# A change to a kernel

A Trainium2 kernel in Tile. Each change is traced through the code before it is run; then its result is given, and at the end why.

## The inputs

The reference program's inputs, by name, type and shape:

~~~text
L0_attn_x: float32 [16, 256, 256]
L0_attn_wq_codes: float32 [256, 2048]
L0_attn_wq_scales: float32 [8, 2048]
L0_attn_bq: float32 [2048]
L0_attn_wk_codes: float32 [256, 2048]
L0_attn_wk_scales: float32 [8, 2048]
L0_attn_bk: float32 [2048]
L0_attn_wv_codes: float32 [256, 2048]
L0_attn_wv_scales: float32 [8, 2048]
L0_attn_bv: float32 [2048]
L0_attn_wo_codes: float32 [2048, 256]
L0_attn_wo_scales: float32 [64, 256]
L0_attn_bo: float32 [256]
L0_ffn_gate_weight: float32 [64, 256]
L0_ffn_Wg: float32 [64, 176, 256]
L0_ffn_Wu: float32 [64, 176, 256]
L0_ffn_Wd: float32 [64, 256, 176]
L0_ffn_Sg: float32 [352, 256]
L0_ffn_Su: float32 [352, 256]
L0_ffn_Sd: float32 [256, 352]
~~~

## The kernel

This version passes the check below. Parts that the changes do not touch are left out, as marked.

~~~python
import math
from contextlib import ExitStack
import concourse.bass as bass
import concourse.tile as tile
from concourse import mybir
from concourse._compat import with_exitstack
from concourse.masks import make_identity, make_upper_triangular
F32 = mybir.dt.float32
F32R = mybir.dt.float32r
I32 = mybir.dt.int32
U32 = mybir.dt.uint32
AF = mybir.ActivationFunctionType
ALU = mybir.AluOpType
AX = mybir.AxisListType
PSUM = bass.MemoryType.PSUM
P = 128
B, S, D = 16, 256, 256
NH, HD = 16, 128
FEAT = NH * HD
T = B * S
NC = T // P
DC = D // P
QB = 32
HPG = 4
NPC = NH // HPG
E, M, CAP, K = 64, 176, 96, 6
NG, TG, GS = 8, 3, 8
MH = M // 2
MS = 352
# ... lines 30 to 32 left out
EG = 4
CG = 4
MS_CH = [(0, 128), (128, 128), (256, 96)]
RW = D + 16
ME, MW = D + 1, D + 1 + K
EWB = 5
NY = 3
SG0 = NC // CG // 2
# ... lines 41 to 43 left out
def block_kernel(ctx, tc, x, wq, sq, wk, sk, wv, sv, wo, so, bqk, bv, bo, gateT, wg, wu, wd, sgT, suT, sdT, out):
    nc = tc.nc
    x_v = x.rearrange("(c p) d -> p c d", p=P)
    out_v = out.rearrange("(c p) d -> p c d", p=P)
    dram = ctx.enter_context(tc.tile_pool(name="dram", bufs=1, space=bass.MemoryType.DRAM))
    h_d = dram.tile([T, D], F32, name="h_d")
    hT_d = dram.tile([P, NC // CG, DC, CG * P], F32, name="hT_d")
    ovT_d = dram.tile([E, T], F32, name="ovT_d")
    buf_d = dram.tile([E * CAP, RW], F32, name="buf_d")
    y_ds = [dram.tile([T + CAP, D], F32, name=f"y{i}_d") for i in range(NY)]
    keep = ctx.enter_context(tc.tile_pool(name="keep", bufs=1))
    xs = keep.tile([P, NC, D], F32, name="xs")
    lastt = keep.tile([P, E], F32, name="lastt")
    ident = keep.tile([P, P], F32, name="ident")
    eps_t = keep.tile([P, 1], F32, name="eps_t")
    nc.vector.memset(eps_t, EPS)
    make_identity(nc, ident)
    def layer_stats(pool, src, n, tag):
        st = pool.tile([P, n, 6], F32, tag=f"{tag}st", name=f"{tag}st")
        mv = pool.tile([P, n, 2], F32, tag=f"{tag}mv", name=f"{tag}mv")
        for c in range(n):
            nc.vector.bn_stats(st[:, c, :], src[:, c, :])
            nc.vector.bn_aggr(mv[:, c, :], st[:, c, :])
        sd = pool.tile([P, n], F32, tag=f"{tag}sd", name=f"{tag}sd")
        rs = pool.tile([P, n], F32, tag=f"{tag}rs", name=f"{tag}rs")
        nc.scalar.activation(sd, mv[:, :, 1], AF.Sqrt, bias=eps_t)
        nc.vector.reciprocal(rs, sd)
        return mv, rs
# ... lines 72 to 101 stand in the diff
        nc.gpsimd.iota(empty[:, D : D + 1].bitcast(I32), [[0, 1]], base=T, channel_multiplier=1)
        nc.gpsimd.memset(empty[:, ME : ME + K], -1.0)
        for c in range(0, 4, 2):
            nc.sync.dma_start(xs[:, c : c + 2, :], x_v[:, c : c + 2, :])
        bqk_t = cp.tile([P, NH, 2], F32, name="bqk_t")
        nc.sync.dma_start(bqk_t, bqk)
        bv_t = cp.tile([P, NH], F32, name="bv_t")
        nc.sync.dma_start(bv_t, bv)
        FW = HPG * HD
        wqs, wks, wvs, wos = [], [], [], []
        if split:
            bits = cp.tile([P, FW], I32, name="bits")
            nc.vector.memset(bits, 0)
        def load_piece(w, codes, scale_rows, f, nm):
            c = wk2.tile([P, f], F32, tag="codes", name=f"c{nm}") if split else w
            nc.sync.dma_start(c, codes)
            s = wk2.tile([P, f], F32, tag="scale", name=f"s{nm}")
# ... lines 119 to 131 left out
        def load_wo(j):
            w = wp.tile([P, HPG, D], wt, tag=f"wo{j}", name=f"wo{j}")
            for k in range(HPG):
                h = j * HPG + k
                load_piece(
                    w[:, k, :], wo[h * P : (h + 1) * P, :],
                    so[h * (P // QB) : (h + 1) * (P // QB), :], D, f"wo{h}",
                )
            wos.append(w)
        for j in range(NPC):
            load_w(wq, sq, wqs, "wq", j)
            load_w(wk, sk, wks, "wk", j)
            load_w(wv, sv, wvs, "wv", j)
        for c in range(4, NC, 4):
            nc.sync.dma_start(xs[:, c : c + 4, :], x_v[:, c : c + 4, :])
# ... lines 147 to 156 stand in the diff
            for i, sv_ in enumerate((sq, sk, sv, so)):
                nc.sync.dma_start(sc_bits[:, i, :].bitcast(F32), sv_.rearrange("a b -> (a b)").rearrange("(p f) -> p f", p=P))
        def parts_of(pool, shape, tag, name, bufs):
            if not split:
                return [pool.tile(shape, F32, tag=tag, name=name, bufs=bufs)]
            return [pool.tile(shape, F32R, tag=f"{tag}{i}", name=f"{name}_{i}", bufs=bufs) for i in range(2)]
        def clear_slots():
            with tc.issue_after(marks[-1].ins):
                nc.vector.memset(empty[:, 0:D], 0.0)
            nc.sync.dma_start(buf_d.rearrange("(e c) d -> c e d", c=CAP), empty.unsqueeze(1).to_broadcast([CAP, E, RW]))
        def clear_sums(i):
            with tc.issue_after(marks[-1].ins):
                nc.vector.memset(zero, 0.0)
            r0 = 0 if i else SG0 * CG * P
            n = (T - r0) // P
            nc.sync.dma_start(
                y_ds[i][r0:T].rearrange("(p r) d -> p r d", p=P), zero.unsqueeze(1).to_broadcast([P, n, D])
            )
            nc.sync.dma_start(y_ds[i][T : T + CAP], zero[0:CAP, 0:D])
        stats = {}
        def in_stats(c0, n):
            mv, rs = layer_stats(cp, xs[:, c0 : c0 + n, :], n, f"in{c0}")
            for c in range(n):
                stats[c0 + c] = (mv[:, c, 0:1], rs[:, c : c + 1])
        xnT = {}
        def norm_in(b):
            xn = at.tile([P, 2, D], F32, tag="xn", name=f"xn{b}")
# ... lines 184 to 190 stand in the diff
            xnT[b] = parts_of(at, [P, DC, S], "xnT", f"xnT{b}", 2)
            nc.scalar.copy(xnT[b][0], pt)
            if split:
                nc.vector.tensor_tensor(xnT[b][1], pt, xnT[b][0].bitcast(F32), ALU.subtract)
        vs = {}
# ... lines 196 to 202 stand in the diff
                    pv, lhsT=x[:, dc, c * P : (c + 1) * P], rhs=wvs[j][:, dc, :],
                    start=i == 0, stop=i == len(terms) - 1,
                )
            nc.scalar.copy(vs[b, j][:, c, :], pv)
        qks, pexp, pT, oT = {}, {}, {}, {}
        marks = []
        def project_qk(b, h):
            j, o = h // HPG, (h % HPG) * HD
            pq = ps.tile([P, 2, S], F32, tag="qk", name=f"pq{b}_{h}")
            for m, w in enumerate((wqs[j], wks[j])):
                terms = [(x, dc) for dc in range(DC) for x in xnT[b]]
                for i, (x, dc) in enumerate(terms):
                    nc.tensor.matmul(
                        pq[:, m, :], lhsT=w[:, dc, o : o + HD], rhs=x[:, dc, :],
# ... lines 217 to 221 left out
        def scores(b, h):
# ... lines 223 to 236 left out
            rs = at.tile([P, 2], F32, tag="rsum", name=f"rsum{b}_{h}")
# ... lines 238 to 241 left out
        def turn(b, h):
            pe = pexp.pop((b, h))
            pt = ps.tile([P, 2, S], F32, tag="pt", name=f"pt{b}_{h}", bufs=1)
# ... lines 245 to 248 left out
            nc.scalar.copy(pT[b, h], pt)
        def weigh(b, h):
            if h == 0:
                oT[b] = parts_of(at, [P, NH, S], "oT", f"oT{b}", 1)
            t = pT.pop((b, h))
            v, o = vs[b, h // HPG], (h % HPG) * HD
            po = ps.tile([P, S], F32, tag="o", name=f"po{b}_{h}", bufs=1)
            for kc in range(2):
                nc.tensor.matmul(po, lhsT=v[:, kc, o : o + HD], rhs=t[:, kc, :], start=kc == 0, stop=kc == 1)
            nc.vector.tensor_scalar_add(oT[b][0][:, h, :], po, bv_t[:, h : h + 1])
            if split:
                nc.vector.scalar_tensor_tensor(
                    oT[b][1][:, h, :], po, bv_t[:, h : h + 1], oT[b][0][:, h, :].bitcast(F32), ALU.add, ALU.subtract
                )
        att = {}
# ... lines 264 to 273 stand in the diff
                        pp, lhsT=x[:, h, c * P : (c + 1) * P], rhs=wos[h // HPG][:, h % HPG, :],
                        start=i == 0, stop=i == len(terms) - 1,
# ... lines 276 to 288 stand in the diff
                bounds_check=T - 1, oob_is_err=False,
            )
            hls.append(hl)
        hls = []
        def put_last():
# ... lines 294 to 445 stand in the diff
            f2 = cp.tile([P, 2], F32, name="f2")
            nc.vector.tensor_reduce(f2[:, 0:1], bits, AX.X, ALU.max)
# ... lines 448 to 454 stand in the diff
            flag = keep.tile([1, 1], I32, name="flag")
            nc.vector.tensor_scalar_min(flag, ff, 1.0)
            return flag
        flag = None
        in_stats(0, 4)
        norm_in(0)
        for c in range(2):
            project_v(0, 0, c)
        steps = [(b, h) for b in range(B) for h in range(NH)]
        n = len(steps)
        routing = []
        for i in range(n + 4):
            if i < n:
                b, h = steps[i]
                if i == 8:
                    in_stats(4, NC - 4)
# ... lines 471 to 474 left out
                if h == 10 and b + 1 < B:
# ... lines 476 to 478 left out
                scores(*steps[i - 1])
            if i < n and i % 2 == 0 and i + HPG < n:
                bb, hh = steps[i + HPG]
                project_v(bb, hh // HPG, (i % HPG) // 2)
            if 2 <= i <= n + 1:
                turn(*steps[i - 2])
# ... lines 485 to 492 stand in the diff
                routing.pop(0)
            if split and i == 48:
                flag = find_bits()
        for r in routing:
# ... lines 497 to 513 stand in the diff
        ol = cp.tile([E, D], F32, name="ol")
        sg_t = cp.tile([P, DC, MS], F32, name="sg_t")
        nc.sync.dma_start(sg_t, sgT.rearrange("(c p) m -> p c m", p=P))
        su_t = cp.tile([P, DC, MS], F32, name="su_t")
        nc.sync.dma_start(su_t, suT.rearrange("(c p) m -> p c m", p=P))
# ... lines 519 to 552 stand in the diff
            w_u = ewp.tile([P, EG, DC, M], F32, tag="wu", name=f"wu{g}")
            nc.sync.dma_start(w_u, wu[:, g * EG : (g + 1) * EG])
# ... lines 555 to 598 stand in the diff
            nc.vector.tensor_copy(acts[e], pt)
# ... lines 600 to 692 stand in the diff
    from concourse.bass_utils import run_bass_kernel_spmd
    a = {k: np.asarray(v) for k, v in inputs.items()}
    A, F = "L0_attn_", "L0_ffn_"
    def experts_in(w):
        return w.reshape(E, M, DC, P).transpose(3, 0, 2, 1)
    arrays = {
        "x": a[A + "x"].reshape(T, D),
        "wq": a[A + "wq_codes"], "sq": a[A + "wq_scales"],
        "wk": a[A + "wk_codes"], "sk": a[A + "wk_scales"],
        "wv": a[A + "wv_codes"], "sv": a[A + "wv_scales"],
        "wo": a[A + "wo_codes"], "so": a[A + "wo_scales"],
        "bqk": np.stack([a[A + "bq"].reshape(NH, HD).T, a[A + "bk"].reshape(NH, HD).T], axis=2),
# ... lines 705 to 714 left out
    args = [
        nc.dram_tensor(k, v.shape, mybir.dt.from_np(v.dtype), kind="ExternalInput").ap() for k, v in arrays.items()
    ]
    args.append(nc.dram_tensor("out", (T, D), F32, kind="ExternalOutput").ap())
# ... lines 719 to 722 left out
~~~

## The check

Each version is built for the chip and then run in the instruction-level simulator with its race detector on. The run must end, and the outputs must be finite and agree with the reference within bounds. A version can fail by a data race, a semaphore race, a deadlock, NaN or inf, wrong values, a read of memory that it has not written, or a refusal by the build. The simulator fills memory that was never written with NaN and refuses most reads of bytes that still belong to an earlier tile. Tile gives a tile its slot at its first write; tiles of one tag take their slots in the order in which the code first writes them, while other ready work may be reordered; a deadlock over slots is found when the kernel is built. The race detector takes semaphore waits and drains, with what follows from them, as order. Queue order serves between TensorE's matmuls and transposes, except in the row-tile case below; on another engine it does not order a compute instruction's write after an earlier compute instruction's read, whatever the distance. It also counts as data races, when nothing orders them, two engines on one PSUM bank and 32-partition quadrant, reads included; two matmuls from different row tiles of one tiling mode into one bank and quadrant; and two Pool instructions in which different Q7 cores both read or both write the same 16 partitions, the cores being counted from each operand's start partition. A wait on an engine's compute instruction covers its earlier compute instructions. Most reads of SBUF or PSUM bytes last written under another tensor's name are refused, padding included.

## Change 1, to the kernel above

~~~diff
--- before.py
+++ after.py
@@ -72,30 +72,34 @@
     def attention(split):
         wt = F32R if split else F32
         nm_ = "a" if split else "b"
-        ph1 = ExitStack()
+        ph1, ph0 = ExitStack(), ExitStack()
+        rc = ph0.enter_context(tc.tile_pool(name="rc" + nm_, bufs=1, side="right"))
+        psm = ph0.enter_context(tc.tile_pool(name="psm" + nm_, bufs=2, side="right", space=PSUM, reuse_waits="tile"))
         wp = ph1.enter_context(tc.tile_pool(name="wp" + nm_, bufs=1))
         cp = ph1.enter_context(tc.tile_pool(name="cp" + nm_, bufs=1))
         at = ph1.enter_context(tc.tile_pool(name="at" + nm_, bufs=2))
         ps = ph1.enter_context(tc.tile_pool(name="ps" + nm_, bufs=2, space=PSUM))
-        tri0 = cp.tile([P, P], F32, name="tri0")
+        tri0 = rc.tile([P, P], F32, name="tri0")
         make_upper_triangular(nc, tri0, diag=False)
-        tri = cp.tile([P, P], F32R, name="tri")
+        tri = rc.tile([P, P], F32R, name="tri")
         nc.vector.tensor_copy(tri, tri0)
-        ones = cp.tile([P, P], F32R, name="ones")
+        ones = rc.tile([P, P], F32R, name="ones")
         nc.vector.tensor_scalar(ones, tri0, 0.0, 1.0, ALU.mult, ALU.add)
-        iota = cp.tile([P, E], F32, name="iota")
+        iota = rc.tile([P, E], F32, name="iota")
         nc.gpsimd.iota(iota, [[1, E]], base=0, channel_multiplier=0, allow_small_or_imprecise_dtypes=True)
-        tokid = cp.tile([P, NC], F32, name="tokid")
+        base = rc.tile([P, E], F32, name="base")
+        nc.gpsimd.iota(base, [[CAP, E]], base=1, channel_multiplier=0, allow_small_or_imprecise_dtypes=True)
+        tokid = rc.tile([P, NC], F32, name="tokid")
         nc.gpsimd.iota(tokid, [[P, NC]], base=0, channel_multiplier=1, allow_small_or_imprecise_dtypes=True)
-        toki = cp.tile([P, NC], I32, name="toki")
+        toki = rc.tile([P, NC], I32, name="toki")
         nc.gpsimd.iota(toki, [[P, NC]], base=0, channel_multiplier=1)
-        far = cp.tile([P, 1], F32, name="far")
+        far = rc.tile([P, 1], F32, name="far")
         nc.gpsimd.iota(far, [[0, 1]], base=8192, channel_multiplier=8192, allow_small_or_imprecise_dtypes=True)
         nc.vector.memset(lastt, 0.0)
-        run = cp.tile([P, E], F32, name="run")
+        run = rc.tile([P, E], F32, name="run")
         nc.vector.memset(run, 0.0)
         stage = ExitStack()
-        wk2 = stage.enter_context(tc.tile_pool(name="wk2" + nm_, bufs=2))
+        wk2 = stage.enter_context(tc.tile_pool(name="wk2" + nm_, bufs=4, side="right"))
         zero = cp.tile([P, 256], F32, name="zero")
         empty = cp.tile([CAP, RW], F32, name="empty")
         nc.gpsimd.memset(empty[:, D:RW], 0.0)
@@ -147,10 +151,10 @@
         for j in range(NPC):
             load_wo(j)
         stage.close()
-        rt = ph1.enter_context(tc.tile_pool(name="rt" + nm_, bufs=1, reuse_waits="tile"))
-        bo_t = cp.tile([P, D], F32, name="bo_t")
+        rt = ph0.enter_context(tc.tile_pool(name="rt" + nm_, bufs=1, side="right", reuse_waits="tile"))
+        bo_t = rc.tile([P, D], F32, name="bo_t")
         nc.sync.dma_start(bo_t, bo.partition_broadcast(P))
-        gate_t = cp.tile([P, DC, E], F32, name="gate_t")
+        gate_t = rc.tile([P, DC, E], F32, name="gate_t")
         nc.sync.dma_start(gate_t, gateT.rearrange("(c p) e -> p c e", p=P))
         if split:
             sc_bits = cp.tile([P, 4, P], I32, name="sc_bits")
@@ -184,7 +188,7 @@
             for c in range(2):
                 mean, rstd = stats[2 * b + c]
                 nc.vector.tensor_scalar(xn[:, c, :], xs[:, 2 * b + c, :], mean, rstd, ALU.subtract, ALU.mult)
-            pt = ps.tile([P, DC, S], F32, tag="misc", name=f"xnp{b}")
+            pt = psm.tile([P, DC, S], F32, tag="misc", name=f"xnp{b}")
             for dc in range(DC):
                 for c in range(2):
                     nc.tensor.transpose(pt[:, dc, c * P : (c + 1) * P], xn[:, c, dc * P : (dc + 1) * P], ident)
@@ -196,7 +200,7 @@
         def project_v(b, j, c):
             if c == 0:
                 vs[b, j] = at.tile([P, 2, FW], F32, tag="v", name=f"v{b}_{j}", bufs=2)
-            pv = ps.tile([P, FW], F32, tag="misc", name=f"pv{b}_{j}_{c}")
+            pv = psm.tile([P, FW], F32, tag="misc", name=f"pv{b}_{j}_{c}")
             terms = [(x, dc) for dc in range(DC) for x in xnT[b]]
             for i, (x, dc) in enumerate(terms):
                 nc.tensor.matmul(
@@ -264,10 +268,10 @@
         def project_out(b):
             g = b // 2
             if b % 2 == 0:
-                att[g] = at.tile([P, CG, D], F32, tag="att", name=f"att{g}", bufs=1)
+                att[g] = rt.tile([P, CG, D], F32, tag="att", name=f"att{g}", bufs=1)
             o = oT.pop(b)
             for c in range(2):
-                pp = ps.tile([P, D], F32, tag="misc", name=f"pp{b}_{c}")
+                pp = psm.tile([P, D], F32, tag="misc", name=f"pp{b}_{c}")
                 terms = [(x, h) for h in range(NH) for x in o]
                 for i, (x, h) in enumerate(terms):
                     nc.tensor.matmul(
@@ -276,13 +280,13 @@
                     )
                 nc.vector.tensor_tensor(att[g][:, (b % 2) * 2 + c, :], pp, bo_t, ALU.add)
         def last_tokens():
-            pl = ps.tile([E, P], F32, tag="misc", name="lastp")
+            pl = psm.tile([E, P], F32, tag="misc", name="lastp")
             nc.tensor.transpose(pl, lastt, ident)
             lf = rt.tile([E, 1], F32, name="lf")
             nc.vector.tensor_reduce(lf, pl, AX.X, ALU.max)
             li = rt.tile([E, 1], I32, name="li")
             nc.vector.tensor_copy(li, lf)
-            hl = rt.tile([P, DC, CG * P], F32, tag="hT", name="hl")[0:E, 0, 0:D]
+            hl = rt.tile([E, D], F32, name="hl")
             nc.gpsimd.indirect_dma_start(
                 out=hl, out_offset=None, in_=h_d[:, :],
                 in_offset=bass.IndirectOffsetOnAxis(ap=li[:, 0:1], axis=0),
@@ -294,152 +298,158 @@
             ins = nc.gpsimd.dma_start(buf_d.rearrange("(e c) d -> e c d", c=CAP)[:, CAP - 1, 0:D], hls[0])
             tc.declare_no_dep(ins.ins, group="scatter" + nm_, reason="the scatters fill no last slot")
             tc.add_to_no_dep_group("scatter" + nm_, ins.ins)
-        def route(g):
-            c0 = g * CG
-            a = att.pop(g)
-            mv, rs = layer_stats(at, a, CG, "n2")
-            for c in range(CG):
+        def route(c0, n):
+            g, c1 = c0 // CG, c0 % CG
+            final = c0 + n == NC
+            def tile_of(*shape, dt=F32, tag, bufs=1):
+                t = rt.tile([P, CG * shape[0], *shape[1:]], dt, tag=tag, name=f"{tag}{c0}", bufs=bufs)
+                return t[:, 0 : n * shape[0]]
+            a = att[g][:, c1 : c1 + n, :]
+            mv, rs = layer_stats(rt, a, n, "n2")
+            for c in range(n):
                 nc.vector.tensor_scalar(a[:, c, :], a[:, c, :], mv[:, c, 0:1], rs[:, c : c + 1], ALU.subtract, ALU.mult)
-            x1 = xs[:, c0 : c0 + CG, :]
+            x1 = xs[:, c0 : c0 + n, :]
             nc.vector.tensor_add(x1, x1, a)
             yield
-            h = rt.tile([P, CG, RW], F32, tag="h", name=f"h{g}", bufs=2)
-            mv, rs = layer_stats(at, x1, CG, "n3")
-            for c in range(CG):
+            h = tile_of(1, RW, tag="h", bufs=2)
+            mv, rs = layer_stats(rt, x1, n, "n3")
+            for c in range(n):
                 nc.vector.tensor_scalar(h[:, c, 0:D], x1[:, c, :], mv[:, c, 0:1], rs[:, c : c + 1], ALU.subtract, ALU.mult)
-            nc.gpsimd.dma_start(h_d.rearrange("(c p) d -> p c d", p=P)[:, c0 : c0 + CG, :], h[:, :, 0:D])
-            nc.vector.tensor_copy(h[:, :, D].bitcast(I32), toki[:, c0 : c0 + CG])
+            nc.gpsimd.dma_start(h_d.rearrange("(c p) d -> p c d", p=P)[:, c0 : c0 + n, :], h[:, :, 0:D])
+            nc.vector.tensor_copy(h[:, :, D].bitcast(I32), toki[:, c0 : c0 + n])
             nc.vector.memset(h[:, :, MW + K : RW], 0.0)
             yield
-            hT = rt.tile([P, DC, CG * P], F32, tag="hT", name=f"hT{g}")
+            hT = rt.tile([P, DC, CG * P], F32, tag="hT", name=f"hT{c0}")[:, :, 0 : n * P]
             for dc in range(DC):
-                pt = ps.tile([P, CG * P], F32, tag="misc", name=f"hp{g}_{dc}")
-                for c in range(CG):
+                pt = psm.tile([P, n * P], F32, tag="misc", name=f"hp{c0}_{dc}")
+                for c in range(n):
                     nc.tensor.transpose(pt[:, c * P : (c + 1) * P], h[:, c, dc * P : (dc + 1) * P], ident)
                 nc.scalar.copy(hT[:, dc, :], pt)
-            nc.scalar.dma_start(hT_d[:, g], hT)
+            nc.scalar.dma_start(hT_d[:, g, :, c1 * P : (c1 + n) * P], hT)
             yield
-            pl = ps.tile([P, CG, E], F32, tag="misc", name=f"pl{g}")
-            for c in range(CG):
+            pl = psm.tile([P, n, E], F32, tag="misc", name=f"pl{c0}")
+            for c in range(n):
                 for dc in range(DC):
                     nc.tensor.matmul(
                         pl[:, c, :], lhsT=hT[:, dc, c * P : (c + 1) * P], rhs=gate_t[:, dc, :],
                         start=dc == 0, stop=dc == DC - 1,
                     )
-            mx = rt.tile([P, CG], F32, tag="mx", name=f"mx{g}")
+            mx = tile_of(1, tag="mx")
             nc.vector.tensor_reduce(mx, pl, AX.X, ALU.max)
-            z = rt.tile([P, CG, E], F32, tag="z", name=f"z{g}")
-            nc.vector.tensor_tensor(z, pl, mx.unsqueeze(2).to_broadcast([P, CG, E]), ALU.subtract)
-            ez = rt.tile([P, CG, E], F32, tag="ez", name=f"ez{g}")
+            z = tile_of(1, E, tag="z")
+            nc.vector.tensor_tensor(z, pl, mx.unsqueeze(2).to_broadcast([P, n, E]), ALU.subtract)
+            ez = tile_of(1, E, tag="ez")
             nc.scalar.activation(ez, z, AF.Exp)
-            zs = rt.tile([P, CG], F32, tag="zs", name=f"zs{g}")
+            zs = tile_of(1, tag="zs")
             nc.vector.tensor_reduce(zs, ez, AX.X, ALU.add)
-            zr = rt.tile([P, CG], F32, tag="zr", name=f"zr{g}")
+            zr = tile_of(1, tag="zr")
             nc.vector.reciprocal(zr, zs)
             yield
-            gm = rt.tile([P, CG, NG], F32, tag="gm", name=f"gm{g}")
+            gm = tile_of(1, NG, tag="gm")
             nc.vector.tensor_reduce(gm, z.rearrange("p c (g s) -> p c g s", s=GS), AX.X, ALU.max)
-            gv = rt.tile([P, CG, 8], F32, tag="gv", name=f"gv{g}")
-            gi = rt.tile([P, CG, 8], U32, tag="gi", name=f"gi{g}")
-            for c in range(CG):
+            gv = tile_of(1, 8, tag="gv")
+            gi = tile_of(1, 8, dt=U32, tag="gi")
+            for c in range(n):
                 nc.vector.max(gv[:, c, :], gm[:, c, :])
                 nc.vector.max_index(gi[:, c, :], gv[:, c, :], gm[:, c, :])
-            gf = rt.tile([P, CG, TG], F32, tag="gf", name=f"gf{g}")
+            gf = tile_of(1, TG, tag="gf")
             nc.vector.tensor_copy(gf, gi[:, :, 0:TG])
-            go = rt.tile([P, CG, TG, NG], F32, tag="go", name=f"go{g}")
+            go = tile_of(1, TG, NG, tag="go")
             nc.vector.tensor_tensor(
-                go, iota[:, 0:NG].unsqueeze(1).unsqueeze(1).to_broadcast([P, CG, TG, NG]),
-                gf.unsqueeze(3).to_broadcast([P, CG, TG, NG]), ALU.is_equal,
+                go, iota[:, 0:NG].unsqueeze(1).unsqueeze(1).to_broadcast([P, n, TG, NG]),
+                gf.unsqueeze(3).to_broadcast([P, n, TG, NG]), ALU.is_equal,
             )
-            gk = rt.tile([P, CG, NG], F32, tag="gk", name=f"gk{g}")
+            gk = tile_of(1, NG, tag="gk")
             nc.vector.tensor_reduce(gk, go.rearrange("p c k g -> p c g k"), AX.X, ALU.add)
-            gb = rt.tile([P, CG, NG], F32, tag="gb", name=f"gb{g}")
+            gb = tile_of(1, NG, tag="gb")
             nc.vector.tensor_scalar(gb, gk, -FLOOR, FLOOR, ALU.mult, ALU.add)
-            key = rt.tile([P, CG, E], F32, tag="key", name=f"key{g}")
+            key = tile_of(1, E, tag="key")
             key4 = key.rearrange("p c (g s) -> p (c g) s", s=GS)
             nc.vector.scalar_tensor_tensor(
                 key4, z.rearrange("p c (g s) -> p (c g) s", s=GS), FLOOR,
-                gk.rearrange("p c g -> p (c g)").unsqueeze(2).to_broadcast([P, CG * NG, GS]), ALU.max, ALU.mult,
+                gk.rearrange("p c g -> p (c g)").unsqueeze(2).to_broadcast([P, n * NG, GS]), ALU.max, ALU.mult,
             )
             nc.vector.tensor_tensor(
-                key4, key4, gb.rearrange("p c g -> p (c g)").unsqueeze(2).to_broadcast([P, CG * NG, GS]), ALU.add
+                key4, key4, gb.rearrange("p c g -> p (c g)").unsqueeze(2).to_broadcast([P, n * NG, GS]), ALU.add
             )
             yield
-            kv = rt.tile([P, CG, 8], F32, tag="kv", name=f"kv{g}")
-            ki = rt.tile([P, CG, 8], U32, tag="ki", name=f"ki{g}")
-            for c in range(CG):
+            kv = tile_of(1, 8, tag="kv")
+            ki = tile_of(1, 8, dt=U32, tag="ki")
+            for c in range(n):
                 nc.vector.max(kv[:, c, :], key[:, c, :])
                 nc.vector.max_index(ki[:, c, :], kv[:, c, :], key[:, c, :])
-            ek = rt.tile([P, CG, 8], F32, tag="ek", name=f"ek{g}")
+            ek = tile_of(1, 8, tag="ek")
             nc.scalar.activation(ek, kv, AF.Exp)
             nc.vector.tensor_tensor(
-                h[:, :, MW : MW + K], ek[:, :, 0:K], zr.unsqueeze(2).to_broadcast([P, CG, K]), ALU.mult
+                h[:, :, MW : MW + K], ek[:, :, 0:K], zr.unsqueeze(2).to_broadcast([P, n, K]), ALU.mult
             )
-            kf = rt.tile([P, CG * K], F32, tag="kf", name=f"kf{g}")
-            nc.vector.tensor_copy(kf.rearrange("p (c k) -> p c k", k=K), ki[:, :, 0:K])
             nc.vector.tensor_copy(h[:, :, ME : ME + K], ki[:, :, 0:K])
-            oh = rt.tile([P, CG * K, E], F32, tag="oh", name=f"oh{g}")
+            k2 = tile_of(2, tag="k2")
+            nc.vector.tensor_copy(k2.rearrange("p (c k) -> p c k", k=2), ki[:, :, K:8])
+            oh = tile_of(2, E, tag="oh")
             nc.vector.tensor_tensor(
-                oh, iota.unsqueeze(1).to_broadcast([P, CG * K, E]),
-                kf.unsqueeze(2).to_broadcast([P, CG * K, E]), ALU.is_equal,
+                oh, iota.unsqueeze(1).to_broadcast([P, n * 2, E]), k2.unsqueeze(2).to_broadcast([P, n * 2, E]), ALU.is_equal
             )
+            oh4 = oh.rearrange("p (c k) e -> p c k e", k=2)
+            for c in range(n):
+                nc.vector.match_replace(key[:, c, :], kv[:, c, :], key[:, c, :], 1.0)
+            mk = tile_of(1, E, dt=F32R, tag="mk")
+            mkf = mk.bitcast(F32)
+            nc.vector.scalar_tensor_tensor(mk, key, 0.5, oh4[:, :, 0, :], ALU.is_ge, ALU.subtract)
+            nc.vector.tensor_tensor(mk, mkf, oh4[:, :, 1, :], ALU.subtract)
             yield
-            mk = rt.tile([P, CG, E], F32R, tag="mk", name=f"mk{g}")
-            with nc.allow_low_precision(reason="the choices of a token differ: sums are 0 or 1"):
-                nc.vector.tensor_reduce(mk, oh.rearrange("p (c k) e -> p c e k", k=K), AX.X, ALU.add)
-            mkf = mk.bitcast(F32)
-            runs = rt.tile([P, CG + 1, E], F32R, tag="runs", name=f"runs{g}")
+            runs = rt.tile([P, CG + 1, E], F32R, tag="runs", name=f"runs{c0}")
             nc.vector.tensor_copy(runs[:, 0, :], run)
-            for c in range(CG):
+            for c in range(n):
                 nc.vector.tensor_add(runs[:, c + 1, :], runs[:, c, :].bitcast(F32), mkf[:, c, :])
                 nc.vector.scalar_tensor_tensor(
                     lastt, mkf[:, c, :], tokid[:, c0 + c : c0 + c + 1], lastt, ALU.mult, ALU.max
                 )
-            nc.vector.tensor_copy(run, runs[:, CG, :].bitcast(F32))
-            pp = ps.tile([P, CG, E], F32, tag="misc", name=f"pos{g}")
-            nc.tensor.matmul(pp, lhsT=ones, rhs=runs[:, 0:CG, :], start=True, stop=False)
+            nc.vector.tensor_copy(run, runs[:, n, :].bitcast(F32))
+            pp = psm.tile([P, n, E], F32, tag="misc", name=f"pos{c0}")
+            nc.tensor.matmul(pp, lhsT=ones, rhs=runs[:, 0:n, :], start=True, stop=False)
             nc.tensor.matmul(pp, lhsT=tri, rhs=mk, start=False, stop=True)
-            pos = rt.tile([P, CG, E], F32, tag="key", name=f"posn{g}")
+            pos = tile_of(1, E, tag="key")
             nc.scalar.copy(pos, pp)
-            if g == NC // CG - 1:
+            if final:
                 last_tokens()
             yield
-            oh4 = oh.rearrange("p (c k) e -> p c k e", k=K)
-            nc.vector.tensor_tensor(oh4, oh4, pos.unsqueeze(2).to_broadcast([P, CG, K, E]), ALU.mult)
-            pk = rt.tile([P, CG * K], F32, tag="pk", name=f"pk{g}")
-            nc.vector.tensor_reduce(pk, oh, AX.X, ALU.add)
-            pc = rt.tile([P, CG * K], F32, tag="pc", name=f"pc{g}")
-            nc.vector.tensor_scalar_min(pc, pk, float(CAP - 1))
-            sf = rt.tile([P, CG * K], F32, tag="sf", name=f"sf{g}")
-            nc.vector.scalar_tensor_tensor(sf, kf, float(CAP), pc, ALU.mult, ALU.add)
-            ov = rt.tile([P, CG * K], F32, tag="ov", name=f"ov{g}")
-            nc.vector.tensor_scalar(ov, pk, float(CAP - 1), far, ALU.is_ge, ALU.mult)
-            nc.vector.tensor_add(ov, ov, sf)
-            si = rt.tile([P, CG * K], I32, tag="si", name=f"si{g}", bufs=2)
-            nc.vector.tensor_copy(si, ov)
-            for c in range(CG):
+            low = tile_of(1, E, tag="low")
+            nc.vector.scalar_tensor_tensor(low, pos, float(CAP - 1), mkf, ALU.is_lt, ALU.mult)
+            num = tile_of(1, E, tag="z")
+            nc.vector.tensor_tensor(num, pos, base.unsqueeze(1).to_broadcast([P, n, E]), ALU.add)
+            nc.vector.tensor_tensor(num, num, low, ALU.mult)
+            sv = tile_of(1, 8, tag="sv")
+            for c in range(n):
+                nc.vector.max(sv[:, c, :], num[:, c, :])
+            ov = tile_of(1, 8, tag="ov")
+            nc.vector.tensor_scalar(ov, sv, 0.0, far, ALU.is_equal, ALU.mult)
+            si = tile_of(1, 8, dt=I32, tag="si", bufs=2)
+            nc.vector.scalar_tensor_tensor(si, ov, -1.0, sv, ALU.add, ALU.add)
+            for c in range(n):
                 for k in range(K):
                     ins = nc.gpsimd.indirect_dma_start(
                         out=buf_d[:, :],
-                        out_offset=bass.IndirectOffsetOnAxis(ap=si[:, c * K + k : c * K + k + 1], axis=0),
+                        out_offset=bass.IndirectOffsetOnAxis(ap=si[:, c, k : k + 1], axis=0),
                         in_=h[:, c, :], in_offset=None,
                         bounds_check=E * CAP - 1, oob_is_err=False,
                     )
                     tc.declare_no_dep(ins.ins, group="scatter" + nm_, reason="no two write one row within the bound")
                     tc.add_to_no_dep_group("scatter" + nm_, ins.ins)
-            if g == NC // CG - 1:
+            if final:
                 put_last()
             yield
-            wov = rt.tile([P, CG, E], F32, tag="z", name=f"wov{g}")
-            nc.vector.scalar_tensor_tensor(wov, pos, float(CAP - 1), mkf, ALU.is_ge, ALU.mult)
-            nc.vector.tensor_tensor(ez, ez, zr.unsqueeze(2).to_broadcast([P, CG, E]), ALU.mult)
+            wov = tile_of(1, E, tag="z")
+            nc.vector.tensor_tensor(wov, mkf, low, ALU.subtract)
+            nc.vector.tensor_tensor(ez, ez, zr.unsqueeze(2).to_broadcast([P, n, E]), ALU.mult)
             nc.vector.tensor_tensor(wov, wov, ez, ALU.mult)
-            pt = ps.tile([E, CG * P], F32, tag="misc", name=f"wovp{g}")
-            for c in range(CG):
+            pt = psm.tile([E, n * P], F32, tag="misc", name=f"wovp{c0}")
+            for c in range(n):
                 nc.tensor.transpose(pt[:, c * P : (c + 1) * P], wov[:, c, :], ident)
-            ovT = rt.tile([P, DC, CG * P], F32, tag="hT", name=f"ovT{g}")[0:E, 0, :]
+            yield
+            ovT = rt.tile([P, DC, CG * P], F32, tag="hT", name=f"ovT{c0}")[0:E, 0, 0 : n * P]
             nc.scalar.copy(ovT, pt)
-            nc.scalar.dma_start(ovT_d[:, c0 * P : (c0 + CG) * P], ovT)
+            nc.scalar.dma_start(ovT_d[:, c0 * P : (c0 + n) * P], ovT)
         def find_bits():
             nc.vector.tensor_scalar(bits, bits, LOW, None, ALU.bitwise_and)
             nc.vector.tensor_scalar(sc_bits, sc_bits, MANT, None, ALU.bitwise_and)
@@ -448,7 +458,7 @@
             nc.vector.tensor_reduce(f2[:, 1:2], sc_bits.rearrange("p a b -> p (a b)"), AX.X, ALU.max)
             f1 = cp.tile([P, 1], F32, name="f1")
             nc.vector.tensor_reduce(f1, f2, AX.X, ALU.max)
-            pf = ps.tile([1, P], F32, tag="misc", name="pf")
+            pf = psm.tile([1, P], F32, tag="misc", name="pf")
             nc.tensor.transpose(pf, f1, ident)
             ff = cp.tile([1, 1], F32, name="ff")
             nc.vector.tensor_reduce(ff, pf, AX.X, ALU.max)
@@ -485,8 +495,10 @@
             if i >= 4 and i % NH == 3:
                 bb = i // NH - 1
                 project_out(bb)
-                if bb % 2 == 1:
-                    routing.append(route(bb // 2))
+                if bb == B - 2:
+                    routing.append(route(2 * bb, 2))
+                elif bb % 2 == 1 and bb < B - 1:
+                    routing.append(route(2 * bb - 2, CG))
             if 3 <= i <= n + 2:
                 weigh(*steps[i - 3])
             if routing and next(routing[0], 0) == 0:
@@ -497,17 +509,16 @@
             for _ in r:
                 pass
         ph1.close()
-        return flag
-    def ffn(nm_):
-        ph2 = ExitStack()
+        return flag, route(NC - 2, 2), ph0
+    def ffn(nm_, last_route, ph0):
+        EN = mybir.EngineType
+        ph2, ph3, ph4 = ExitStack(), ExitStack(), ExitStack()
         cp = ph2.enter_context(tc.tile_pool(name="cp2" + nm_, bufs=1, reuse_waits="tile"))
         ep = ph2.enter_context(tc.tile_pool(name="ep" + nm_, bufs=2, reuse_waits="tile"))
-        ph3 = ExitStack()
         ewp = ph3.enter_context(tc.tile_pool(name="ewp" + nm_, bufs=EWB, reuse_waits="tile"))
-        xp = ph3.enter_context(tc.tile_pool(name="xp" + nm_, bufs=2, reuse_waits="tile"))
         ps = ph2.enter_context(tc.tile_pool(name="ps2" + nm_, bufs=2, space=PSUM, reuse_waits="tile"))
-        iota = cp.tile([CAP, E], F32, name="eiota")
-        nc.gpsimd.iota(iota, [[1, E]], base=0, channel_multiplier=0, allow_small_or_imprecise_dtypes=True)
+        eids = cp.tile([CAP, E], F32, name="eids")
+        nc.gpsimd.iota(eids, [[1, E]], base=0, channel_multiplier=0, allow_small_or_imprecise_dtypes=True)
         last = cp.tile([CAP, 1], F32, name="last")
         nc.gpsimd.iota(last, [[0, 1]], base=0, channel_multiplier=1, allow_small_or_imprecise_dtypes=True)
         nc.vector.tensor_scalar(last, last, float(CAP - 1), None, ALU.is_equal)
@@ -519,34 +530,44 @@
         sd_t = cp.tile([P, len(MS_CH), D], F32, name="sd_t")
         for i, (m0, m) in enumerate(MS_CH):
             nc.sync.dma_start(sd_t[0:m, i, :], sdT[m0 : m0 + m, :])
-        hTs = {}
+        hTs, aTs, gus = {}, {}, {}
         def load_h(g):
             hTs[g] = ep.tile([P, DC, CG * P], F32, tag="hT", name=f"hs{g}")
             nc.scalar.dma_start(hTs[g], hT_d[:, g])
-        aTs = {}
-        def shared_in(g):
-            hT = hTs.pop(g)
-            aTs[g] = ep.tile([P, len(MS_CH), CG * P], F32, tag="aT", name=f"aT{g}")
-            for i, (m0, m) in enumerate(MS_CH):
-                pgu = []
-                for w in (sg_t, su_t):
-                    pg = ps.tile([P, CG * P], F32, tag="a", name=f"sp{g}_{i}", bufs=4)
-                    for dc in range(DC):
-                        nc.tensor.matmul(
-                            pg[0:m, :], lhsT=w[:, dc, m0 : m0 + m], rhs=hT[:, dc, :], start=dc == 0, stop=dc == DC - 1
-                        )
-                    pgu.append(pg)
-                sg = ep.tile([P, CG * P], F32, tag="ssg", name=f"ssg{g}_{i}")
-                nc.scalar.activation(sg[0:m, :], pgu[0][0:m, :], AF.Silu)
-                nc.vector.tensor_mul(aTs[g][0:m, i, :], sg[0:m, :], pgu[1][0:m, :])
+        def shared_in(g, i):
+            m0, m = MS_CH[i]
+            gus[g, i] = []
+            for w in (sg_t, su_t):
+                pg = ps.tile([P, CG * P], F32, tag="a", name=f"sp{g}_{i}", bufs=4)
+                for dc in range(DC):
+                    nc.tensor.matmul(
+                        pg[0:m, :], lhsT=w[:, dc, m0 : m0 + m], rhs=hTs[g][:, dc, :], start=dc == 0, stop=dc == DC - 1
+                    )
+                gus[g, i].append(pg)
+        def shared_act(g, i):
+            m = MS_CH[i][1]
+            if i == 0:
+                aTs[g] = ep.tile([P, len(MS_CH), CG * P], F32, tag="aT", name=f"aT{g}")
+            pg, pu = gus.pop((g, i))
+            sg = ep.tile([P, CG * P], F32, tag="ssg", name=f"ssg{g}_{i}")
+            nc.scalar.activation(sg[0:m, :], pg[0:m, :], AF.Silu)
+            nc.vector.tensor_mul(aTs[g][0:m, i, :], sg[0:m, :], pu[0:m, :])
         def shared_out(po, g, c, start, stop):
             for i, (m0, m) in enumerate(MS_CH):
                 nc.tensor.matmul(
                     po, lhsT=aTs[g][0:m, i, c * P : (c + 1) * P], rhs=sd_t[0:m, i, :],
                     start=start and i == 0, stop=stop and i == len(MS_CH) - 1,
                 )
+        def shared_put(g):
+            s = ep.tile([P, CG, D], F32, tag="ssg2", name=f"s{g}", bufs=1)
+            for c in range(0, CG, 2):
+                po = ps.tile([P, 2, D], F32, tag="o", name=f"so{g}_{c}")
+                for i in range(2):
+                    shared_out(po[:, i, :], g, c + i, True, True)
+                nc.scalar.copy(s[:, c : c + 2, :], po)
+            nc.scalar.dma_start(y_ds[0][g * CG * P : (g + 1) * CG * P].rearrange("(c p) d -> p c d", p=P), s)
         NG_ = E // EG
-        wts, bns, bufTs, wcs, prods, acts, obs = {}, {}, {}, {}, {}, {}, {}
+        wts, bns, bTs, wcs, prods, acts, obs = {}, {}, {}, {}, {}, {}, {}
         def load_group(g):
             w_g = ewp.tile([P, EG, DC, M], F32, tag="wg", name=f"wg{g}")
             nc.sync.dma_start(w_g, wg[:, g * EG : (g + 1) * EG])
@@ -555,44 +576,73 @@
             w_d = ewp.tile([MH, EG, 2, D], F32, tag="wd", name=f"wd{g}")
             nc.sync.dma_start(w_d, wd[:, g * EG : (g + 1) * EG])
             wts[g] = (w_g, w_u, w_d)
+        def shared_steps():
+            units = [(g, i) for g in range(SG0) for i in range(len(MS_CH))]
+            for n, (g, i) in enumerate(units):
+                shared_in(g, i)
+                yield
+                if n >= 1:
+                    shared_act(*units[n - 1])
+                if i == 0 and g >= 1:
+                    if g + 1 < SG0:
+                        load_h(g + 1)
+                    yield
+                    shared_put(g - 1)
+            shared_act(*units[-1])
+            shared_put(SG0 - 1)
+        with tc.manual_schedule(engines={EN.PE, EN.DVE, EN.Activation, EN.SP}):
+            load_h(0)
+            load_h(1)
+            for g in range(EWB):
+                load_group(g)
+            sh = shared_steps()
+            next(sh)
+            for _ in last_route:
+                next(sh, None)
+            for _ in sh:
+                pass
+        ph0.close()
+        xp = ph4.enter_context(tc.tile_pool(name="xp" + nm_, bufs=2, side="right", reuse_waits="tile"))
+        pst = ph4.enter_context(tc.tile_pool(name="pst" + nm_, bufs=2, side="right", space=PSUM, reuse_waits="tile"))
         def load_buf(g, eng=nc.scalar):
-            bns[g] = xp.tile([CAP, EG, RW], F32, tag="bn", name=f"bn{g}", bufs=4)
+            bns[g] = xp.tile([CAP, EG, RW], F32, tag="bn", name=f"bn{g}", bufs=5)
             eng.dma_start(bns[g], buf_d.rearrange("(g j c) d -> g c j d", j=EG, c=CAP)[g])
-        def turn_group(g):
+        def slot_weights(g):
             bn = bns[g]
-            bufTs[g] = xp.tile([P, DC, EG * CAP], F32, tag="bT", name=f"bT{g}")
-            for dc in range(DC):
-                pt = ps.tile([P, EG * CAP], F32, tag="a", name=f"bp{g}_{dc}", bufs=4)
-                for j in range(EG):
-                    nc.tensor.transpose(
-                        pt[:, j * CAP : (j + 1) * CAP], bn[:, j, dc * P : (dc + 1) * P], ident[0:CAP, 0:CAP]
-                    )
-                nc.vector.tensor_copy(bufTs[g][:, dc, :], pt)
             eq = xp.tile([CAP, EG, K], F32, tag="eq", name=f"eq{g}")
             nc.vector.tensor_tensor(
                 eq, bn[:, :, ME : ME + K],
-                iota[:, g * EG : (g + 1) * EG].unsqueeze(2).to_broadcast([CAP, EG, K]), ALU.is_equal,
+                eids[:, g * EG : (g + 1) * EG].unsqueeze(2).to_broadcast([CAP, EG, K]), ALU.is_equal,
             )
             nc.vector.tensor_tensor(eq, eq, bn[:, :, MW : MW + K], ALU.mult)
             wcs[g] = xp.tile([CAP, EG], F32, tag="wc", name=f"wc{g}")
             nc.vector.tensor_reduce(wcs[g], eq, AX.X, ALU.add)
             nc.vector.tensor_scalar_add(wcs[g], wcs[g], last[:, 0:1])
+        def rows_turn(e):
+            bn, j = bns[e // EG], e % EG
+            pt = pst.tile([P, DC, CAP], F32, tag="t", name=f"bp{e}")
+            for dc in range(DC):
+                nc.tensor.transpose(pt[:, dc, :], bn[:, j, dc * P : (dc + 1) * P], ident[0:CAP, 0:CAP])
+            bTs[e] = xp.tile([P, DC, CAP], F32, tag="bT", name=f"bT{e}", bufs=3)
+            nc.vector.tensor_copy(bTs[e], pt)
         def expert_in(e):
             g, j = e // EG, e % EG
+            bT = bTs.pop(e)
             pg = ps.tile([CAP, 2, M], F32, tag="a", name=f"pg{e}", bufs=4)
             for m in range(2):
                 for dc in range(DC):
                     nc.tensor.matmul(
-                        pg[:, m, :], lhsT=bufTs[g][:, dc, j * CAP : (j + 1) * CAP],
-                        rhs=wts[g][m][:, j, dc, :], start=dc == 0, stop=dc == DC - 1,
+                        pg[:, m, :], lhsT=bT[:, dc, :], rhs=wts[g][m][:, j, dc, :], start=dc == 0, stop=dc == DC - 1
                     )
             sg = xp.tile([CAP, M], F32, tag="sg", name=f"sg{e}")
             nc.scalar.activation(sg, pg[:, 0, :], AF.Silu)
+            return sg, pg
+        def expert_mul(e, sg, pg):
             prods[e] = xp.tile([CAP, M], F32, tag="prod", name=f"prod{e}")
             nc.vector.tensor_mul(prods[e], sg, pg[:, 1, :])
         def expert_turn(e):
             a = prods.pop(e)
-            pt = ps.tile([MH, 2, CAP], F32, tag="t", name=f"ap{e}")
+            pt = pst.tile([MH, 2, CAP], F32, tag="t", name=f"ap{e}")
             for mc in range(2):
                 nc.tensor.transpose(pt[:, mc, :], a[:, mc * MH : (mc + 1) * MH], ident[0:CAP, 0:CAP])
             acts[e] = xp.tile([MH, 2, CAP], F32, tag="act", name=f"act{e}")
@@ -600,93 +650,123 @@
         def expert_out(e):
             g, j = e // EG, e % EG
             if j == 0:
-                obs[g] = xp.tile([CAP, EG, D], F32, tag="ob", name=f"ob{g}")
+                obs[g] = xp.tile([CAP, EG, D], F32, tag="ob", name=f"ob{g}", bufs=3)
             a = acts.pop(e)
             po = ps.tile([CAP, D], F32, tag="o", name=f"eo{e}")
             for mc in range(2):
                 nc.tensor.matmul(po, lhsT=a[:, mc, :], rhs=wts[g][2][:, j, mc, :], start=mc == 0, stop=mc == 1)
             nc.scalar.mul(obs[g][:, j, :], po, wcs[g][:, j : j + 1])
-            y_d = y_ds[e % NY]
             nc.gpsimd.indirect_dma_start(
-                out=y_d[:, :], out_offset=bass.IndirectOffsetOnAxis(ap=bns[g][:, j, D : D + 1].bitcast(I32), axis=0),
+                out=y_ds[e % NY][:, :],
+                out_offset=bass.IndirectOffsetOnAxis(ap=bns[g][:, j, D : D + 1].bitcast(I32), axis=0),
                 in_=obs[g][:, j, :], in_offset=None,
                 bounds_check=T + CAP - 1, oob_is_err=True, compute_op=ALU.add,
             )
             if j == EG - 1:
                 nc.scalar.dma_start(ol[g * EG : (g + 1) * EG, :], obs[g][CAP - 1 : CAP, :, :])
-        load_h(0)
-        load_h(1)
-        for g in range(EWB):
-            load_group(g)
-        for g in range(SG0):
-            shared_in(g)
-            if g + 2 < SG0:
-                load_h(g + 2)
-            s = ep.tile([P, CG, D], F32, tag="y", name=f"s{g}")
-            for c in range(0, CG, 2):
-                po = ps.tile([P, 2, D], F32, tag="o", name=f"so{g}_{c}")
-                for i in range(2):
-                    shared_out(po[:, i, :], g, c + i, True, True)
-                nc.scalar.copy(s[:, c : c + 2, :], po)
-            nc.scalar.dma_start(y_ds[0][g * CG * P : (g + 1) * CG * P].rearrange("(c p) d -> p c d", p=P), s)
-        for g in range(4):
-            load_buf(g, nc.gpsimd)
-        turn_group(0)
-        for e in range(E + 2):
-            g, j = e // EG, e % EG
-            if e < E:
-                if j == 2 and g >= 1 and g + EWB - 1 < NG_:
-                    load_group(g + EWB - 1)
-                if j == 2 and g >= 2 and g + 2 < NG_:
-                    load_buf(g + 2)
-                if j == 1 and g + 1 < NG_:
-                    turn_group(g + 1)
-                expert_in(e)
-            if 1 <= e <= E:
-                expert_turn(e - 1)
-            if e >= 2:
-                expert_out(e - 2)
-        ph3.close()
-        yp = ph2.enter_context(tc.tile_pool(name="yp" + nm_, bufs=2, reuse_waits="tile"))
         order = [x for i in range(SG0) for x in (SG0 + i, i)]
         pieces = [(g * CG, CG) for g in order[:-1]] + [(order[-1] * CG + i, 2) for i in range(0, CG, 2)]
-        load_h(order[0])
-        load_h(order[2])
-        for c0, n in pieces:
-            g, r = c0 // CG, slice(c0 * P, (c0 + n) * P)
-            if g >= SG0:
-                shared_in(g)
-                if g + 2 < NC // CG:
-                    load_h(g + 2)
-            ys = [yp.tile([P, CG, D], F32, tag=f"y{i}", name=f"y{i}_{c0}")[:, 0:n, :] for i in range(NY)]
-            ovT = yp.tile([E, CG * P], F32, tag="ovT", name=f"ovT{c0}")[:, 0 : n * P]
-            nc.sync.dma_start(ovT, ovT_d[:, r])
-            for i in range(NY):
-                nc.sync.dma_start(ys[i], y_ds[i][r].rearrange("(c p) d -> p c d", p=P))
-            y = yp.tile([P, CG, D], F32, tag="y", name=f"y{c0}")[:, 0:n, :]
-            nc.gpsimd.tensor_add(y, ys[0], ys[1])
-            nc.vector.tensor_add(y, y, ys[2])
-            for c in range(0, n, 2):
-                po = ps.tile([P, 2, D], F32, tag="o", name=f"ov{c0}_{c}")
-                for i in range(2):
-                    if g >= SG0:
-                        shared_out(po[:, i, :], g, c0 % CG + c + i, True, False)
-                    nc.tensor.matmul(
-                        po[:, i, :], lhsT=ovT[:, (c + i) * P : (c + i + 1) * P], rhs=ol, start=g < SG0, stop=True
+        with tc.manual_schedule():
+            for g in range(4):
+                load_buf(g, nc.gpsimd)
+            rows_turn(0)
+            rows_turn(1)
+            slot_weights(0)
+            load_h(SG0)
+            load_h(SG0 + 1)
+            for e in range(E + 2):
+                g, j = e // EG, e % EG
+                if e + 2 < E:
+                    rows_turn(e + 2)
+                if e < E:
+                    sg, pg = expert_in(e)
+                if 1 <= e <= E:
+                    expert_turn(e - 1)
+                if e < E:
+                    expert_mul(e, sg, pg)
+                if j == 2 and g + 1 < NG_:
+                    slot_weights(g + 1)
+                if e >= 2:
+                    expert_out(e - 2)
+                if j == 3 and g >= 1 and g + 3 < NG_:
+                    load_buf(g + 3)
+                if j == 1 and g >= 1 and g + EWB - 1 < NG_:
+                    load_group(g + EWB - 1)
+                if e >= E:
+                    shared_in(SG0, e - E)
+                    if e > E:
+                        shared_act(SG0, 0)
+            ph4.close()
+            ph3.close()
+            yp = ph2.enter_context(tc.tile_pool(name="yp" + nm_, bufs=2, reuse_waits="tile"))
+            loaded = {}
+            def load_y(n):
+                c0, k = pieces[n]
+                r = slice(c0 * P, (c0 + k) * P)
+                ovT = yp.tile([E, CG * P], F32, tag="ovT", name=f"ovT{c0}")[:, 0 : k * P]
+                nc.sync.dma_start(ovT, ovT_d[:, r])
+                ys = [yp.tile([P, CG, D], F32, tag=f"y{i}", name=f"y{i}_{c0}")[:, 0:k, :] for i in range(NY)]
+                for i in range(NY):
+                    nc.sync.dma_start(ys[i], y_ds[i][r].rearrange("(c p) d -> p c d", p=P))
+                loaded[n] = ovT, ys
+            def sum_y(n):
+                c0, k = pieces[n]
+                ys = loaded[n][1]
+                y = yp.tile([P, CG, D], F32, tag="y", name=f"y{c0}")[:, 0:k, :]
+                nc.gpsimd.tensor_add(y, ys[0], ys[1])
+                nc.vector.tensor_add(y, y, ys[2])
+                return y
+            def finish(n, y):
+                c0, k = pieces[n]
+                g = c0 // CG
+                ovT = loaded.pop(n)[0]
+                for c in range(0, k, 2):
+                    po = ps.tile([P, 2, D], F32, tag="o", name=f"ov{c0}_{c}")
+                    for i in range(2):
+                        if g >= SG0:
+                            shared_out(po[:, i, :], g, c0 % CG + c + i, True, False)
+                        nc.tensor.matmul(
+                            po[:, i, :], lhsT=ovT[:, (c + i) * P : (c + i + 1) * P], rhs=ol, start=g < SG0, stop=True
+                        )
+                    nc.vector.tensor_tensor(y[:, c : c + 2, :], y[:, c : c + 2, :], po, ALU.add)
+                mv, rs = layer_stats(yp, y, k, "n4" if k == CG else "n5")
+                nb = yp.tile([P, CG], F32, tag="nb", name=f"nb{c0}")[:, 0:k]
+                nc.vector.scalar_tensor_tensor(nb, mv[:, :, 0], -1.0, rs, ALU.mult, ALU.mult)
+                for c in range(k):
+                    nc.scalar.activation(
+                        y[:, c, :], y[:, c, :], AF.Identity, bias=nb[:, c : c + 1], scale=rs[:, c : c + 1]
                     )
-                nc.vector.tensor_tensor(y[:, c : c + 2, :], y[:, c : c + 2, :], po, ALU.add)
-            mv, rs = layer_stats(yp, y, n, "n4" if n == CG else "n5")
-            for c in range(n):
-                nc.vector.tensor_scalar(y[:, c, :], y[:, c, :], mv[:, c, 0:1], rs[:, c : c + 1], ALU.subtract, ALU.mult)
-            (nc.gpsimd if n == CG else nc.vector).tensor_add(y, y, xs[:, c0 : c0 + n, :])
-            nc.sync.dma_start(out_v[:, c0 : c0 + n, :], y)
-        ph2.close()
-    flag = attention(True)
-    ffn("a")
+                (nc.gpsimd if k == CG else nc.vector).tensor_add(y, y, xs[:, c0 : c0 + k, :])
+                nc.sync.dma_start(out_v[:, c0 : c0 + k, :], y)
+            load_y(0)
+            load_y(1)
+            shared_in(SG0, 2)
+            shared_act(SG0, 1)
+            for n in range(len(pieces)):
+                g = pieces[n][0] // CG
+                nxt = g + 1 if g >= SG0 and g + 1 < NC // CG else None
+                if nxt:
+                    shared_in(nxt, 0)
+                if g >= SG0:
+                    shared_act(g, 2)
+                y = sum_y(n)
+                finish(n, y)
+                if n + 2 < len(pieces):
+                    load_y(n + 2)
+                if nxt:
+                    shared_act(nxt, 0)
+                    shared_in(nxt, 1)
+                    shared_in(nxt, 2)
+                    shared_act(nxt, 1)
+                    if nxt + 1 < NC // CG:
+                        load_h(nxt + 1)
+            ph2.close()
+    flag, r, ph0 = attention(True)
+    ffn("a", r, ph0)
     more = nc.values_load(flag[0:1, 0:1], min_val=0, max_val=1)
     with tc.If(more != 0):
-        attention(False)
-        ffn("b")
+        _, r, ph0 = attention(False)
+        ffn("b", r, ph0)
 def kernel(**inputs):
     import numpy as np
     import concourse.bacc as bacc
~~~

### Trace

1. Hunks in order.
   - Constants, `psm` (PSUM, 2 bufs) and later `rt` move to a right-hand stack `ph0`; `base` is new; `wk2` goes to 4 bufs on the right.
   - `bo_t` and `gate_t` move to `rc`; `xnp`, `pv`, `pp`, `lastp` and `pf` move to `psm`; `att` moves to `rt`; `hl` becomes its own `[E, D]` tile.
   - `route(g)` becomes `route(c0, n)`: slot numbers now come from `max` over `num`, and `mk` from `match_replace`. A yield splits `wovp` from `ovT`.
   - Group 7 is routed as two halves; the second half is returned and run inside `ffn`.
   - `ffn` gains `manual_schedule` blocks, `ph4`, `pst`, per-expert `bT`, `bn` bufs 5, `ob` bufs 3, and a software-pipelined tail.

2. Pool stacks. On the right, `rc` opens, then `wk2`; `stage.close()` removes `wk2` before `rt` opens, and `ph0.close()` comes before `xp`. On the left, `ph1` closes before `cp2`, `ep` and `ewp`; `ph4` then `ph3` close before `yp` opens. Each side is last in, first out.

3. PSUM in `ffn`. Tag `a` takes 4 banks, `o` 2, `misc` 2: eight. After `ph0.close()`, `pst` tag `t` takes the 2 that `misc` had. The widest tiles are 512 fp32 (`[P,512]`, `[P,2,256]`), one bank each. `bp` is 192 columns and `pg` 352. It fits exactly.

4. SBUF in the expert phase, in bytes per partition, because it is tight.
   - Keep: 32768 + 256 + 512 + 32 + 32 = 33600.
   - `cp2`: 256 + 32 + 1024 + 2816 + 2816 + 3072 = 10016.
   - `ep`: 8192 + 12288 + 4096 + 4096 = 28672.
   - `ewp`: (5632 + 5632 + 8192) × 5 = 97280.
   - `xp`: 21760 + 192 + 64 + 2304 + 1408 + 1408 + 1536 + 12288 = 40960.
   - The sum is 210528. The Trainium skill's SBUF page gives about 208 KiB usable, 212992. It fits with about 2,300 to spare. While the last route runs, `rc` plus `rt` (about 32 KiB), which together are smaller, stand in place of `xp`.

5. Does the late route use a tile of a closed pool? It reads `att[7]`, `iota`, `base`, `tokid`, `toki`, `far`, `run`, `ones`, `tri`, `gate_t` and `psm`, all in `ph0`; `lastt`, `xs`, `ident` and `eps_t` are in `keep`. `layer_stats(rt, ...)` replaces `at`. `find_bits` ends inside the loop, before `ph1.close()`. Nothing left in `ph1` is touched.

6. Which chunks are routed? With bb = 1, `route(0, 4)`; bb = 13, `route(24, 4)`; bb = 14, `route(28, 2)`; bb = 15 adds nothing, and `route(30, 2)` is returned. All 32 chunks are covered once. `route(28, 2)` starts at i = 243 and needs 10 calls, ending at i = 252, and `project_out(15)` at i = 259 writes `att[7][:, 2:4]`, which the last route reads with c1 = 2. `final` holds only for 30 + 2 = 32.

7. New choice arithmetic. `key` is at most 0 in the chosen groups and FLOOR elsewhere; 24 candidates exceed 8, so all 8 maxima are real candidates. `match_replace` sets these to 1.0, `is_ge` 0.5 gives 1, and `oh4[:, :, 0]` and `[:, :, 1]` remove the entries at `ki[6:8]`. Six ones remain. `ek` reads `kv`, which is not altered. The in-place operand has identical addresses for source and destination.

8. New slot arithmetic. `num = (pos + 1 + 96e) * low`, with `low` 1 where pos < 95 and chosen. `max` returns eight descending, at most six nonzero. Nonzero: si = sv − 1 = 96e + pos. Zero: si = 8192(p + 1) − 1 ≥ 8191, above the bound 6143, so the write is skipped as overflow was before. The order of k no longer follows the weights, but each row carries all six ids and weights, so `eq` still picks the right one. Slot 95 stays for `put_last`. Values stay below 2^24, so fp32 is exact. `wov = mk − low` is exactly the overflow mask.

9. Reused tags in the route. `pos` takes `key` after `mk` has read it; `num` takes `z` after `key` and `ez` read it; `wov` takes `z` after the `max` of `num`. All later readers use the new name. Partial tiles with n = 2 are sliced to 0:n on write and read, and `h` is written in columns 0:256, 256, 257:263, 263:269 and 269:272, so the scatter of 272 columns reads written bytes.

10. Can the extra yield strand `misc`? `wovp` comes at step 9, i ≡ 11 mod 16, and the copy at i ≡ 12, where only one `project_v` intervenes. Two slots serve, and that block lets ready work move. In the manual block only shared work on `a` and `o` comes between.

11. First manual block. `shared_in` n holds two `a` banks while n − 1 still holds two, four in all; `shared_act` frees them in order. `load_h(2)` comes at g = 1, i = 0, after every `shared_in(0, ·)`; aT1 is made after `shared_act(0, 2)`, and aT2 after `shared_put(0)`. The units number 12, driven to the end by the trailing `for _ in sh`. No release lies after its waiter in program order.

12. Expert loop, fixed order on every engine.
   - `bT` (3): bT3 at e = 1 needs bT0, read by `expert_in(0)`.
   - `t` (2): every tile is copied out by the next DVE statement.
   - `act` (2): act[e−1] needs act[e−3], read by `expert_out` one trip earlier.
   - `wc` (2): wc[g+1] at e = 4g + 2 needs wc[g−1], last read in `expert_out(4g−1)` at e = 4g + 1.
   - `ewp`: `load_group(5)` at e = 5 needs wd0, last read by `expert_out(3)` in the same trip, which stands above it.
   - `bn`: bn5 at e = 11 needs bn0, last used at e = 5. bn4 loads at e = 7 and is first turned at e = 14.
   The narrowest, `ewp`, closes by statement order.

13. Tail. Pieces go 4, 0, 5, 1, 6, 2, 7, then two halves of 3. At n = 0, `a` holds (4,2) and (5,0), four banks, then `shared_act(4, 2)` frees two. aT5 takes the slot of aT3; aT6 at n = 2 takes aT4's, last read in `finish(0)`. `load_h(6)` follows the last `shared_in(5, ·)`, and hs4 was done earlier. `load_y(n+2)` stands after `sum_y(n)` and `finish(n)`, which release its slots. At g = 7 `nxt` is None and `shared_act(7, 2)` still runs.

14. Normalisation moved to ScalarE: scale rs, bias −mean·rs, both `[P, 1]` columns, which the skill's ScalarE page permits. It equals the earlier subtract and multiply.

15. DRAM. The shared sums for groups 0 to 3 are written to `y_ds[0]` before the accumulating scatters, all as tracked tiles. The no-dependency group still covers only disjoint in-bound rows plus slot 95. Builder behaviour of `manual_schedule` lies outside the printed code.

16. Weighing. The riskiest new access is `load_group(5)` into wd0's slot under a fixed order, closed by `expert_out(e - 2)` standing before it; next is the space margin of about 2,300 bytes. No failing step was found, so the forecast is a pass, with the residual risk on a build refusal or a slot deadlock.

Verdict before the run: it passes the check (chance of passing: 81 in 100).

### Result

The version passed the check. It also gave the right result on a Trainium2 chip.

## Why change 1 passed

A near version produced NaN or inf:

~~~text
NonfiniteError: y0_d_61 has 65536 nan elements, 100%
~~~

From that version to this one:

~~~diff
--- before.py
+++ after.py
@@ -590,4 +590,5 @@
                     shared_put(g - 1)
             shared_act(*units[-1])
+            shared_put(SG0 - 1)
         with tc.manual_schedule(engines={EN.PE, EN.DVE, EN.Activation, EN.SP}):
             load_h(0)
~~~

The place most easily broken is the last shared group's sum. `clear_sums(0)` starts at `r0 = 0 if i else SG0 * CG * P`, which is 4 × 4 × 128 = 2048, so rows 0 to 2047 of `y_ds[0]` get their first values only from `shared_put`. In `shared_steps` the loop calls `shared_put(g - 1)` only when a next group starts (`i == 0 and g >= 1`). That covers groups 0, 1 and 2. Group 3, rows 1536 to 2047, depends on the `shared_put(SG0 - 1)` after the loop, and the trailing `for _ in sh` drives the generator that far.

The near version lacks exactly that line. Its message reports 65536 NaN elements, 100%, in `y0_d_61`. Group 3 stands last in `order` and is split into pieces of two chunks, and one piece reads 128 × 2 × 256 = 65536 elements. The read is therefore likely the `load_y` of one half of group 3; the message does not name the instruction.

The rule comes from the check: memory that was never written holds NaN. An accumulating scatter does not initialise its destination. Here every row has a writer before the scatters add to it.

The trace in hindsight. The forecast was right. The deciding step is 15, with 11: step 15 says "shared sums for groups 0 to 3 are written to `y_ds[0]`". That is true, but it neither counts the four puts (0 to 2 in the loop, 3 after it) nor notes that `clear_sums(0)` skips rows 0 to 2047, so the reason is only partly given. The totals recount: 210528 bytes, about 2,300 spare, eight PSUM banks, route end at i = 252.

Step 7 needs the value of FLOOR, which is left out; steps 11 to 13 rest on how `manual_schedule` keeps order. The pass settles the build, space and slot doubts of step 16 for this version, and the chip run gave right results.

To carry over. When a loop is pipelined so that each trip finishes the previous unit, count the finishing calls against the units, and check that the last one is issued after the loop. Do this above all where those calls are the only first writer of rows that a clear skips and later adds accumulate onto.
